# A change to a kernel

A Trainium2 kernel in raw Bass. Each change is traced through the code before it is run; then its result is given, and at the end why.

## The inputs

The reference program's inputs, by name, type and shape:

~~~text
x: float32 [1024, 512]
src: int32 [16384]
dst: int32 [16384]
L0_gnn_W: float32 [512, 512]
L0_gnn_b: float32 [512]
L0_ffn_router_w: float32 [512, 8]
L0_ffn_router_b: float32 [8]
L0_ffn_w1: float32 [8, 512, 1024]
L0_ffn_b1: float32 [8, 1024]
L0_ffn_wg: float32 [8, 1024, 1024]
L0_ffn_bg: float32 [8, 1024]
L0_ffn_wv: float32 [8, 1024, 1024]
L0_ffn_bv: float32 [8, 1024]
L0_ffn_w2: float32 [8, 1024, 512]
L0_ffn_b2: float32 [8, 512]
L1_gnn_wc: float32 [512, 512]
L1_gnn_wn: float32 [512, 512]
L1_gnn_bias: float32 [512]
L1_ffn_Wr: float32 [512, 8]
L1_ffn_br: float32 [8]
L1_ffn_W1: float32 [8, 512, 256]
L1_ffn_W2: float32 [8, 512, 256]
L1_ffn_W3: float32 [8, 256, 512]
~~~

## The kernel

This version passes the check below. Parts that the changes do not touch are left out, as marked.

~~~python
import concourse.bass as bass
from concourse import mybir
from contextlib import ExitStack
def gnn_moe_two_layer_kernel(
    nc, x, src, dst, gnn0_w, gnn0_b, router0_w, router0_b, w1, b1, wg, bg, wv, bv, w2, b2,
    wc, wn, gnn1_b, router1_w, router1_b, e1_w1, e1_w2, e1_w3, out,
):
    f32, bf16, f16, i32 = mybir.dt.float32, mybir.dt.bfloat16, mybir.dt.float16, mybir.dt.int32
    ALU = mybir.AluOpType
    ACT = mybir.ActivationFunctionType
    AX = mybir.AxisListType.X
    ds = bass.ds
    P = 128
    T, D = x.shape
    NT = T // P
    DK = D // P
    EDGES = src.shape[0]
    CG = 4
    NG = EDGES // (CG * P)
    E, _, H = w1.shape
    HK = H // P
    HALF = 512
    H1 = e1_w1.shape[2]
    HK1 = H1 // P
    SLOTS0 = 2 * T // P + E
    SLOTS1 = T // P + E
# ... lines 27 to 31 left out
    PIECE = 1024
    W1P, WGP, WVP, W2P = DK * H // PIECE, HK * H // PIECE, HK * H // PIECE, HK * D // PIECE
    UPP, DOWNP = W1P + WGP, WVP + W2P
    EP = UPP + DOWNP
    RING = 4
    ctx = ExitStack()
    with ctx:
        def sb(name, shape, dt=f32):
            return ctx.enter_context(nc.sbuf_tensor(name, shape, dt))
        def sem(name):
            return ctx.enter_context(nc.semaphore(name))
        def dram(name, shape, dt=f32):
            return nc.dram_tensor(name, shape, dt, kind="Internal").ap()
        counts_d = dram("edge_counts", [2, NT, P, T], f16)
        x_saved = dram("x_saved", [T, D])
        slots0_x = dram("slots0_x", [SLOTS0 * P, D])
        slots0_y = dram("slots0_y", [SLOTS0 * P, D])
# ... lines 49 to 55 stand in the diff
            for m in shape:
                n *= m
            words = n if dt in (f32, i32) else n // 2
            v = R[:, at:at + words]
            if dt != f32:
                v = v.bitcast(dt)
            if len(shape) == 2:
                v = v.rearrange("p (a b) -> p a b", a=shape[0])
            if len(shape) == 3:
                v = v.rearrange("p (a b c) -> p a b c", a=shape[0], b=shape[1])
# ... lines 66 to 74 stand in the diff
        AT = wv_flat[:, 0:NT * T // 2].bitcast(f16).rearrange("p (t s) -> p t s", t=NT)
        split_flat = wv_flat[:, NT * T // 2:NT * T // 2 + NT * D].bitcast(f16)
        XA = split_flat[:, 0:NT * D].rearrange("p (i d) -> p i d", i=NT)
        XB = split_flat[:, NT * D:2 * NT * D].rearrange("p (i d) -> p i d", i=NT)
        w2_flat = U_flat[:, (DOWN + WVP) * PIECE:(DOWN + DOWNP) * PIECE]
        MT = w2_flat.rearrange("p (k t) -> p k t", k=DK)
        XNT = w2_flat.rearrange("p (i k t) -> p i k t", i=NT, k=DK)
        ct_stage = region(0, 2, T)
        ca_stage = region(2048, 2, T, dt=f16)
        cb_stage = split_flat[:, 0:2 * T].rearrange("p (a s) -> p a s", a=2)
        oh_src = w2_flat[:, 0:NOH * CG * T // 2].bitcast(bf16).rearrange("p (a b n) -> p a b n", a=NOH, b=CG)
        oh_dst = region(3072, NOH, CG, P, dt=bf16)
        edges_T = region(3584, 2, CG, NG)
        b1_rows = region(3840, P)[0:E * HK]
        zero_b = region(4352, HALF, dt=bf16)
        edges_i = region(0, 2, CG * P, dt=i32)[0:NG]
        edges_f = region(1024, 2, CG * P)[0:NG]
# ... lines 92 to 100 stand in the diff
        eps_t = sb("eps_t", [P, 1])
        tile_lo = sb("tile_lo", [P, NT])
        chunk_up = sb("chunk_up", [P, 1])
        chunk_down = sb("chunk_down", [P, 1])
        e_key = sb("e_key", [P, NT, E])
        e_idx = sb("e_idx", [P, NT, E])
        k128 = sb("k128", [P, E, 8])
        before = sb("before", [P, E, E])
# ... lines 109 to 112 left out
        rtab = sb("rtab", [1, 2 * E + 1], i32)
# ... lines 114 to 118 left out
        slot_cmp = region(8192, SLOTS1 + 1, E)
        sm = sb("sm", [P, 8, NT])
# ... lines 121 to 125 left out
        dinv_ab = sb("dinv_ab", [P, NT, 2], f16)
# ... lines 127 to 138 left out
        dest_i = sb("dest_i", [P, 2, NT], i32)
        PS = ctx.enter_context(nc.psum_tensor("PS", [P, 8, HALF], f32))
        dve_own, act_own, pool_own, pe_own = sem("dve_own"), sem("act_own"), sem("pool_own"), sem("pe_own")
        own_count = {}
        def after(eng, own, ins):
            own_count[id(own)] = own_count.get(id(own), 0) + 1
            ins.then_inc(own, 1)
# ... lines 146 to 152 stand in the diff
        x_moved = sem("x_moved")
        consts_ready = sem("consts_ready")
        oh_free = [sem(f"oh_free{t}") for t in range(NT)]
        oh_ready = [sem(f"oh_ready{t}") for t in range(NT)]
# ... lines 157 to 164 stand in the diff
            def _(sp):
                sp.dma_start(edges_i[:, 0, :], src.rearrange("(k e) -> k e", e=CG * P)).then_inc(edges_in, 16)
                sp.dma_start(edges_i[:, 1, :], dst.rearrange("(k e) -> k e", e=CG * P)).then_inc(edges_in, 16)
                sp.dma_start(W_raw, gnn0_w.rearrange("(o p) d -> p o d", p=P)).then_inc(gnn0_in, 16)
                sp.dma_start(b1_rows[:, :], b1.rearrange("e (j p) -> (e j) p", p=P)).then_inc(gnn0_in, 16)
                sp.dma_start(X[:, :, :], x.rearrange("(i p) d -> p i d", p=P)).then_inc(x_in, 16)
                sp.dma_start(bias_bc, gnn0_b.rearrange("(a d) -> a d", a=1).broadcast_to([P, D])).then_inc(gnn0_in, 16)
# ... lines 172 to 176 left out
                zeros = zero_b.bitcast(f32).rearrange("p (a d) -> p a d", a=1)
                for slots, n in ((slots0_x, SLOTS0), (slots1_x, SLOTS1)):
                    sp.dma_start(slots.rearrange("(p s) d -> p (s d)", p=P).rearrange("p (m c) -> p m c", c=D // 2),
                                 zeros.broadcast_to([P, 2 * n, D // 2])).then_inc(zeros_out, 16)
                for t in range(NT):
                    sp.wait_ge(counts_copied, t + 1)
                    sp.dma_start(counts_d[0, t], ca_stage[:, t % 2, :]).then_inc(counts_out[t % 2], 16)
# ... lines 184 to 191 stand in the diff
            @block.gpsimd
            def _(pool):
                def own(ins):
                    after(pool, pool_own, ins)
                own(nc.gpsimd.memset(ident[:, :], 0.0))
                own(nc.gpsimd.affine_select(out=ident[:, :], in_=ident[:, :], compare_op=ALU.not_equal, fill=1.0,
# ... lines 198 to 205 left out
                nc.gpsimd.iota(iota_h[:, :], [[1, T]], base=0, channel_multiplier=0,
# ... lines 207 to 224 left out
                own(nc.gpsimd.affine_select(out=last_tok[:, :], in_=last_tok[:, :], compare_op=ALU.not_equal, fill=1.0,
                                            base=-(T - 1), pattern=[[P, NT]], channel_multiplier=1))
# ... lines 227 to 237 left out
            def _(dve):
# ... lines 239 to 241 left out
                nc.vector.tensor_copy(edges_f[:, :, :], edges_i[:, :, :]).then_inc(edge_rows, 1)
                dve.wait_ge(edge_rows, 1)
# ... lines 244 to 251 left out
                nc.vector.tensor_scalar(sm[g, 4, :], sm[g, 1, :], chunk_up[g, 0:1], None, ALU.mult).then_inc(span, 1)
                dve.wait_ge(edge_T_ps, 1)
                nc.vector.tensor_copy(edges_T[:, :, :, :], PS[:, 0, 0:2 * CG * NG].rearrange("p (a b k) -> p a b k", a=2, b=CG)
                                      ).then_inc(edge_T_sb, 1)
                dve.wait_ge(span_ps, 1)
                own(nc.vector.tensor_reduce(sm[0:NT, 5, 0:1], PS[0:NT, 1, 0:NG], AX, ALU.max))
                own(nc.vector.tensor_reduce(sm[0:NT, 6, 0:1], PS[0:NT, 1, NG:2 * NG], AX, ALU.max))
# ... lines 259 to 266 stand in the diff
                for t in range(NT):
                    first = dve.value_load(etab[0:1, t:t + 1], min_val=0, max_val=NG - 1)
                    n = dve.value_load(etab[0:1, NT + t:NT + t + 1], min_val=1, max_val=NG)
                    with dve.Fori(0, n) as j:
                        k = nc.s_assert_within(first + j, 0, NG - 1,
                                               skip_runtime_bounds_check_because="a span ends at the last group")
                        dve.wait_ge(oh_free[t], j + 1)
                        buf = dve.snap(j % NOH)
                        for c in range(CG):
                            nc.vector.tensor_scalar(oh_dst[:, ds(buf, 1), c, :],
                                                    iota_h[:, t * P:(t + 1) * P].rearrange("p (a n) -> p a n", a=1),
                                                    edges_T[:, 1, c, ds(k, 1)], None, ALU.is_equal)
                            last = nc.vector.tensor_scalar(oh_src[:, ds(buf, 1), c, :],
                                                           iota_h[:, :].rearrange("p (a n) -> p a n", a=1),
                                                           edges_T[:, 0, c, ds(k, 1)], None, ALU.is_equal)
                        last.then_inc(oh_ready[t], 1)
            @block.tensor
            def _(pe):
                pe.wait_ge(consts_ready, 1)
                pe.wait_ge(edge_rows, 1)
                for m in range(2 * CG):
                    last = nc.tensor.transpose(PS[:, 0, m * NG:(m + 1) * NG], edges_f[:, m // CG, m % CG * P:(m % CG + 1) * P],
                                               ident[0:NG, 0:NG])
                last.then_inc(edge_T_ps, 1)
# ... lines 291 to 300 stand in the diff
                    if t >= 2:
                        pe.wait_ge(counts_copied, t - 1)
                    acc = [PS[:, 2 + 2 * (t % 2) + b, :] for b in range(2)]
                    for b in range(2):
                        last = nc.tensor.matmul(acc[b], zero_b[:, 0:P], zero_b[:, :], start=True, stop=False,
                                                skip_group_check=True)
                    last.then_inc(oh_free[t], NOH)
                    with pe.Fori(0, n) as j:
                        pe.wait_ge(oh_ready[t], j + 1)
                        buf = pe.snap(j % NOH)
                        for c in range(CG):
                            for b in range(2):
                                last = nc.tensor.matmul(acc[b], oh_dst[:, ds(buf, 1), c, :],
                                                        oh_src[:, ds(buf, 1), c, b * HALF:(b + 1) * HALF], start=False,
# ... lines 315 to 317 left out
            def _(act):
                act.wait_ge(etab_ready, 1)
                for t in range(NT):
                    n = act.value_load(etab[0:1, NT + t:NT + t + 1], min_val=1, max_val=NG)
# ... lines 322 to 335 left out
        stats0, std0 = sem("stats0"), sem("std0")
        deg_ps, deg_sb, dinv_ready = sem("deg_ps"), sem("deg_sb"), sem("dinv_ready")
        xn_ready, xa_ready = sem("xn_ready"), sem("xa_ready")
        wdeg_ps, xs_ready, mt_ps, mt_sb, out_ps, out_done = (
            sem(n) for n in "wdeg_ps xs_ready mt_ps mt_sb out_ps out_done".split())
        with nc.Block() as block:
            @block.tensor
            def _(pe):
# ... lines 344 to 363 left out
                for g in range(2 * DK):
# ... lines 365 to 369 left out
                    for m, part in enumerate((XA, XB)):
                        for c in range(NT):
                            last = nc.tensor.matmul(PS[:, 2 + g % 2, :], part[:, c, dk * P:(dk + 1) * P],
# ... lines 373 to 435 left out
        def spread(ap, *shape):
            return ap.rearrange("p (n a) -> p n a", a=1).broadcast_to(list(shape))
        def over_tiles(ap, *shape):
            return ap.rearrange("p (a m) -> p a m", a=1).broadcast_to(list(shape))
        class Norm:
            def __init__(self, n):
                self.stats, self.std, self.normed = sem(f"stats_{n}"), sem(f"std_{n}"), sem(f"normed_{n}")
                self.xnt_ps, self.xnt_sb = sem(f"xnt_ps_{n}"), sem(f"xnt_sb_{n}")
        class Routing(Norm):
            def __init__(self, n):
                super().__init__(n)
                self.logits_ps, self.exp_in, self.exp_out = sem(f"logits_ps_{n}"), sem(f"exp_in_{n}"), sem(f"exp_out_{n}")
                self.mask_ready, self.pos_ps, self.dest_ready = sem(f"mask_ready_{n}"), sem(f"pos_ps_{n}"), sem(f"dest_ready_{n}")
                self.pairs_ready, self.pairs_ps, self.scattered = sem(f"pairs_ready_{n}"), sem(f"pairs_ps_{n}"), sem(f"scattered_{n}")
# ... lines 450 to 461 left out
        def transposes_and_logits(pe, r, xnt, r_sb):
            for i in range(NT + 1):
# ... lines 464 to 471 left out
                if i >= 1 and r_sb is not None:
# ... lines 473 to 476 left out
            if r_sb is not None:
# ... lines 478 to 504 left out
        def slot_tables(own, dve, r, tab, hots):
# ... lines 506 to 514 left out
            for k, hot in enumerate(hots):
# ... lines 516 to 528 left out
        hT = region(0, 2, HK, P, dt=f16)
        gated = region(1024, H)
        h_whole = region(1024, HK, P)
        v_biased = region(2048, HALF)
        gT = region(2560, 2, HK, P, dt=f16)
        bg_bc = region(4096, H)
        bv_bc = region(5120, H)
        b2_bc = region(6144, D)
# ... lines 537 to 551 stand in the diff
        def split_high(piece, block):
            nc.scalar.activation(UH[:, block, 0, :], piece, ACT.Copy, scale=W_UP).then_inc(hi_done, 1)
        def split_low(piece, block):
            nc.vector.scalar_tensor_tensor(UH[:, block, 1, :], piece, W_UP, UH[:, block, 0, :], ALU.mult,
                                           ALU.subtract).then_inc(lo_done, 1)
        def row_bc(ap, n):
            return ap.rearrange("(a d) -> a d", a=1).broadcast_to([P, n])
        with nc.Block() as block:
            r0 = route[0]
            @block.sync
            def _(sp):
                sp.dma_start(x_saved.rearrange("(i p) d -> p i d", p=P), X[:, :, :]).then_inc(x_moved, 16)
                sp.dma_start(bg_bc, row_bc(bg[0], H)).then_inc(bias_in, 16)
                sp.dma_start(bv_bc, row_bc(bv[0], H)).then_inc(bias_in, 16)
                sp.dma_start(b2_bc, row_bc(b2[0], D)).then_inc(bias_in, 16)
# ... lines 567 to 573 stand in the diff
                    after(dve, dve_own, ins)
                norm_tiles(own, r0)
                norm_apply(own, dve, r0)
                dve.wait_ge(r_in, 64)
                dve.wait_ge(r0.logits_ps, 1)
                own(nc.vector.tensor_tensor(rt[:, 0], PS[:, 4, 0:NT * E].rearrange("p (i e) -> p i e", i=NT),
                                            over_tiles(rb_bc[:, :], P, NT, E), ALU.add))
# ... lines 581 to 588 left out
                nc.vector.tensor_tensor(oh_b[:, :, :], rt[:, 1], rt[:, 2], ALU.add).then_inc(r0.mask_ready, 1)
                slot_tables(own, dve, r0, rtab, [rt[:, 1], rt[:, 2]])
                for g in range(3):
                    nc.vector.tensor_scalar(split_at[0:1, g * E:g * E + E - 1], nexp[0:1, 0, 0:E - 1], -1.0, g + 1.0,
                                            ALU.add, ALU.min)
                    last = nc.vector.tensor_scalar(split_at[0:1, g * E + E - 1:g * E + E], nexp[0:1, 0, E - 1:E], 0.0,
                                                   float(SLOTS0), ALU.mult, ALU.add)
# ... lines 596 to 611 stand in the diff
                transposes_and_logits(pe, r0, XNT, rw_sb)
                positions(pe, r0)
            @block.gpsimd
            def _(pool):
                scatter(pool, r0, slots0_x, 2)
        (h_ps, xtr_ps, xT_high, xT_ready, h_biased, hT_high, hT_ready, g_ps, v_ps, g_biased, silu_done, v_ready,
         gated_ready, gtr_ps, gT_high, gT_ready, y_ps, y_free, y_sb, y_stored, xg_in) = (
            sem(n) for n in "h_ps xtr_ps xT_high xT_ready h_biased hT_high hT_ready g_ps v_ps g_biased silu_done "
                            "v_ready gated_ready gtr_ps gT_high gT_ready y_ps y_free y_sb y_stored xg_in".split())
        all_stored, counts_in = sem("all_stored"), sem("counts_in")
        y_filled = [sem(f"y_filled{i}") for i in range(2)]
        def slots_of(eng, tab, e):
            n = eng.value_load(tab[0:1, ds(e, 1)], min_val=1, max_val=NT)
            base = eng.value_load(tab[0:1, ds(E + e, 1)], min_val=0, max_val=SLOTS0 - 2)
# ... lines 626 to 665 stand in the diff
                sp.dma_start(X[:, :, :], x_saved.rearrange("(i p) d -> p i d", p=P)).then_inc(x_moved, 16)
            @block.gpsimd
            def _(pool):
                total = pool.value_load(rtab[0:1, 2 * E:2 * E + 1], min_val=E, max_val=SLOTS0 - 1)
                pool.dma_start(x_slot, slots0_x[0:P, :]).then_inc(xg_in, 16)
                with pool.Fori(1, total + 1) as s:
                    pool.wait_ge(xtr_ps, s)
                    pool.dma_start(x_slot, slots0_x[ds(s * P, P), :]).then_inc(xg_in, 16)
            @block.tensor
            def _(pe):
# ... lines 676 to 679 left out
                def product(out, pairs, start, stop):
                    for n, (left, right) in enumerate(pairs):
# ... lines 682 to 685 left out
                def gate_or_value(first, half, bank, done):
                    last = product(PS[:, bank, :], [
                        (lambda a, k=k: hT[:, a, k, :],
                         lambda b, k=k: UH[:, first + k, b, half * HALF:(half + 1) * HALF]) for k in range(HK)], True, True)
                    last.then_inc(done, 1)
                def gated_transposes(half):
                    for k in range(4):
                        at = half * HALF + k * P
                        last = nc.tensor.transpose(PS[:, half, k * P:(k + 1) * P], gated[:, at:at + P], ident[:, :])
                    last.then_inc(gtr_ps, 1)
                pe.wait_ge(xg_in, 16)
                x_transposes()
                with pe.Fori(0, E // 2) as pair:
# ... lines 699 to 712 stand in the diff
                            pe.wait_ge(xg_in, s * 16 + 32)
# ... lines 714 to 721 stand in the diff
                            pe.wait_ge(lo_done, e * EP + EP)
                            pe.wait_ge(gated_ready, s * 2 + 1)
                            gated_transposes(0)
                            pe.wait_ge(y_free, s + 1)
                            for half in range(2):
                                if half == 1:
                                    pe.wait_ge(gated_ready, s * 2 + 2)
                                    gated_transposes(1)
                                pe.wait_ge(gT_ready, s * 2 + 1 + half)
                                last = product(PS[:, 6, :], [
                                    (lambda a, k=k: gT[:, a, k, :],
# ... lines 733 to 745 stand in the diff
                    dve.wait_ge(xT_high, s + 1)
                    nc.vector.scalar_tensor_tensor(xT[:, 1, :, :], PS[:, 7, :].rearrange("p (k t) -> p k t", k=DK), SPLIT,
                                                   xT[:, 0, :, :], ALU.mult, ALU.subtract).then_inc(xT_ready, 1)
                dve.sem_inc(y_free, 1)
                low_of_x(0)
                with dve.Fori(0, E // 2) as pair:
                    for q in range(2):
                        e = pair * 2 + q
                        n, base = slots_of(dve, rtab, e)
# ... lines 755 to 761 stand in the diff
                                dve.wait_ge(h_ps, s * 2 + 1 + half)
                                bias = b1T[:, ds(e * HK + half * 4, 4)].rearrange("p (k a) -> p k a", a=1)
                                nc.vector.scalar_tensor_tensor(h_whole[:, 4 * half:4 * half + 4, :],
                                                               PS[:, half, :].rearrange("p (k t) -> p k t", k=4),
                                                               H_UP / (W_UP * SPLIT), bias.broadcast_to([P, 4, P]),
                                                               ALU.mult, ALU.add).then_inc(h_biased, 1)
                            for half in range(2):
                                k = slice(4 * half, 4 * half + 4)
                                dve.wait_ge(hT_high, s * 2 + 1 + half)
                                nc.vector.tensor_tensor(hT[:, 1, k, :], h_whole[:, k, :], hT[:, 0, k, :],
# ... lines 772 to 778 stand in the diff
                                dve.wait_ge(g_ps, s * 2 + 1 + half)
# ... lines 780 to 786 stand in the diff
                                dve.wait_ge(v_ps, s * 2 + 1 + half)
                                nc.vector.scalar_tensor_tensor(v_biased, PS[:, 4 + half, :], 1.0 / (W_UP * H_UP),
                                                               bv_bc[:, cols], ALU.mult, ALU.add).then_inc(v_ready, 1)
                                dve.wait_ge(v_ready, s * 2 + 1 + half)
                                dve.wait_ge(silu_done, s * 2 + 1 + half)
                                nc.vector.tensor_tensor(gated[:, cols], gated[:, cols], v_biased,
# ... lines 793 to 810 left out
            def _(act):
# ... lines 812 to 816 left out
                act.wait_ge(xtr_ps, 1)
                high_of_x()
                with act.Fori(0, E // 2) as pair:
                    for q in range(2):
                        e = pair * 2 + q
                        n, base = slots_of(act, rtab, e)
# ... lines 823 to 829 stand in the diff
                            for half in range(2):
                                act.wait_ge(h_biased, s * 2 + 1 + half)
                                k = slice(4 * half, 4 * half + 4)
                                nc.scalar.activation(hT[:, 0, k, :], h_whole[:, k, :], ACT.Copy).then_inc(hT_high, 1)
                            act.wait_ge(xtr_ps, s + 2)
# ... lines 835 to 847 stand in the diff
                                act.wait_ge(gtr_ps, s * 2 + 1 + half)
                                k = slice(4 * half, 4 * half + 4)
                                nc.scalar.activation(gT[:, 0, k, :], PS[:, half, :].rearrange("p (k t) -> p k t", k=4),
                                                     ACT.Copy, scale=G_UP).then_inc(gT_high, 1)
                            split_ahead(2)
                            act.wait_ge(y_sb, s + 1)
                            act.dma_start(slots0_y[ds(s * P, P), :], y_slot).then_inc(y_stored, 16)
# ... lines 855 to 864 stand in the diff
        W3 = U_flat[:, E * DK * 2 * H1:E * (DK * 2 * H1 + HK1 * D)].rearrange("p (e k d) -> p e k d", e=E, k=HK1)
        wc_sb = region(4096, DK, D)
        wn_sb = region(6144, DK, D)
        bias1_bc = region(8192, D)
        picked_in = [sem(f"picked_in{i}") for i in range(NT)]
        gnn1_in, mix1_in = (sem(n) for n in "gnn1_in mix1_in".split())
        indeg_ps, ut_ps, ut_sb, out1_ps, out1_done = (
            sem(n) for n in "indeg_ps ut_ps ut_sb out1_ps out1_done".split())
        mid = Norm("mid")
        zeros_ready = sem("zeros_ready")
        cb_ready, cb_ps, parts_ready, ut_part = (sem(n) for n in "cb_ready cb_ps parts_ready ut_part".split())
        parts_f = region(8704, P)
        zeros_f = region(8960, HALF // 2)
        zeros_h = region(8960, HALF, dt=bf16)
        with nc.Block() as block:
            @block.sync
            def _(sp):
                sp.dma_start(wc_sb, wc.rearrange("(k p) d -> p k d", p=P)).then_inc(gnn1_in, 16)
                sp.dma_start(wn_sb, wn.rearrange("(k p) d -> p k d", p=P)).then_inc(gnn1_in, 16)
                sp.dma_start(bias1_bc, row_bc(gnn1_b, D)).then_inc(gnn1_in, 16)
# ... lines 885 to 926 left out
            def _(pe):
# ... lines 928 to 938 left out
                n_parts = pe.value_load(parts[0:1, 0:1], min_val=1, max_val=2)
                pe.wait_ge(xs_ready, 2 * NT)
                for g in range(2 * DK):
# ... lines 942 to 946 left out
                    with pe.Fori(0, n_parts) as m:
                        for x_part in (XA1, XB1):
                            for c in range(NT):
                                last = nc.tensor.matmul(PS[:, 2 + g % 2, :], x_part[:, c, dk * P:(dk + 1) * P],
                                                        CAB[:, ds(m * NT + c, 1), rh * HALF:(rh + 1) * HALF], start=False,
# ... lines 952 to 983 left out
        with nc.Block() as block:
# ... lines 985 to 992 left out
            def _(dve):
# ... lines 994 to 1010 left out
                own(nc.vector.tensor_scalar(nexp[:, 0:2, :], nexp[:, 0:2, :], float(T), None, ALU.is_ge))
# ... lines 1012 to 1033 left out
            def _(act):
                norm_std(act, r1)
                xnt_copies(act, r1, XNT2)
# ... lines 1037 to 1039 left out
            def _(pe):
                transposes_and_logits(pe, r1, XNT2, rw1_sb)
# ... lines 1042 to 1044 left out
                for m, hot in enumerate((oh_b, oh2_b)):
# ... lines 1046 to 1053 left out
        x1_slot = region(4096, D)
        x1T = region(4608, DK, P)
        y1_slot = region(5120, D)
        left = region(5632, H1)
        act_in = region(5888, H1)
        act_out = region(6144, H1)
        aT = region(6400, HK1, P)
        (ab_ps, x1tr_ps, x1T_ready, left_ready, prod_ready, gelu_done, atr_ps, aT_ready, y1_ps, y1_free, y1_sb,
         y1_stored, x1_in) = (
            sem(n) for n in "ab_ps x1tr_ps x1T_ready left_ready prod_ready gelu_done atr_ps aT_ready y1_ps y1_free y1_sb "
                            "y1_stored x1_in".split())
        with nc.Block() as block:
            @block.sync
            def _(sp):
                total = sp.value_load(rtab1[0:1, 2 * E:2 * E + 1], min_val=E, max_val=SLOTS1 - 1)
                with sp.Fori(0, total) as s:
                    sp.sem_inc(y_filled[1], 16)
                with sp.Fori(total, SLOTS1) as s:
                    sp.dma_start(slots1_y[ds(s * P, P), :], slots1_x[ds(s * P, P), :]).then_inc(y_filled[1], 16)
                sp.wait_ge(y_filled[1], SLOTS1 * 16)
            @block.gpsimd
            def _(pool):
                total = pool.value_load(rtab1[0:1, 2 * E:2 * E + 1], min_val=E, max_val=SLOTS1 - 1)
                pool.dma_start(x1_slot, slots1_x[0:P, :]).then_inc(x1_in, 16)
                with pool.Fori(1, total + 1) as s:
                    pool.wait_ge(x1tr_ps, s)
                    pool.dma_start(x1_slot, slots1_x[ds(s * P, P), :]).then_inc(x1_in, 16)
            @block.tensor
            def _(pe):
# ... lines 1083 to 1086 left out
                def up(e, s):
                    for k in range(DK):
                        last = nc.tensor.matmul(PS[:, ds(s % 2 + 4, 1), :], x1T[:, k, :], W12[:, ds(e, 1), k, :],
# ... lines 1090 to 1096 left out
                total = pe.value_load(rtab1[0:1, 2 * E:2 * E + 1], min_val=E, max_val=SLOTS1 - 1)
                with pe.Fori(0, total) as s:
                    here = pe.value_load(expert_of[0:1, ds(s, 1)], min_val=0, max_val=E - 1)
                    ahead = pe.value_load(expert_of[0:1, ds(s + 1, 1)], min_val=0, max_val=E - 1)
# ... lines 1101 to 1110 left out
                    for k in range(HK1):
                        last = nc.tensor.matmul(PS[:, 2, :], aT[:, k, :], W3[:, ds(here, 1), k, :],
# ... lines 1113 to 1115 left out
            def _(dve):
                dve.sem_inc(y1_free, 1)
                total = dve.value_load(rtab1[0:1, 2 * E:2 * E + 1], min_val=E, max_val=SLOTS1 - 1)
# ... lines 1119 to 1122 left out
                with dve.Fori(0, total) as s:
                    dve.wait_ge(ab_ps, s + 1)
                    nc.vector.tensor_copy(left, PS[:, ds(s % 2 + 4, 1), 0:H1]).then_inc(left_ready, 1)
# ... lines 1126 to 1128 left out
                    nc.vector.tensor_tensor(act_in, PS[:, ds(s % 2 + 4, 1), H1:2 * H1], left, ALU.mult).then_inc(prod_ready, 1)
# ... lines 1130 to 1137 left out
            def _(act):
                act.sem_inc(y1_stored, 16)
                total = act.value_load(rtab1[0:1, 2 * E:2 * E + 1], min_val=E, max_val=SLOTS1 - 1)
                with act.Fori(0, total) as s:
# ... lines 1142 to 1144 left out
                    act.dma_start(slots1_y[ds(s * P, P), :], y1_slot).then_inc(y1_stored, 16)
                act.wait_ge(y1_stored, total * 16 + 16)
                act.sem_inc(all_stored, 1)
        final_x, stored = sem("final_x"), sem("stored")
# ... lines 1149 to 1175 left out
def kernel(**inputs):
# ... lines 1177 to 1186 left out
    for i, (shape, dtype) in enumerate(_OUTS):
# ... lines 1188 to 1193 left out
~~~

## The check

Each version is built for the chip and then run in the instruction-level simulator with its race detector on. The run must end, and the outputs must be finite and agree with the reference within bounds. A version can fail by a data race, a semaphore race, a deadlock, NaN or inf, wrong values, a read of memory that it has not written, or a refusal by the build. The simulator fills memory that was never written with NaN and refuses most reads of bytes that still belong to an earlier tile.

## Change 1, to the kernel above

~~~diff
--- before.py
+++ after.py
@@ -49,7 +49,7 @@
         slots1_x = dram("slots1_x", [SLOTS1 * P, D])
         slots1_y = dram("slots1_y", [SLOTS1 * P, D])
         X = sb("X", [P, NT, D])
-        U = sb("U", [P, 2 * UPP + DOWNP, PIECE])
+        U = sb("U", [P, 2 * UPP + 1 + DOWNP, PIECE])
         R = sb("R", [P, 9216])
         def region(at, *shape, dt=f32):
             n = 1
@@ -66,9 +66,20 @@
             return v
         U_flat = U[:, :, :].rearrange("p b c -> p (b c)")
         UH = U[:, :, :].bitcast(f16).rearrange("p b (a c) -> p b a c", a=2)
-        UP0, DOWN, UP1 = 0, UPP, UPP + DOWNP
+        UP0, UP1, DOWN = 0, UPP + 1, 2 * UPP + 1
         ring = X[:, :, :].rearrange("p i d -> p (i d)").rearrange("p (r c) -> p r c", r=RING)
-        raw0 = U[:, UP1:UP1 + UPP, :]
+        W1_AT, WG_AT = (UP0, UP1 + WGP), (UP0 + W1P, UP1)
+        def up_group(q, g):
+            n = UPP // 3
+            return (list(range(UP0 + g * n, UP0 + (g + 1) * n)), list(range(UP1 + UPP - 1 - g * n, UP1 + UPP - 1 - (g + 1) * n, -1)))[q]
+        def raw_piece(q, block):
+            return U[:, block + 1 - 2 * q, :]
+        def load_up(eng, q, g, e):
+            blocks = sorted(up_group(q, g))
+            w, first = (w1, blocks[0] - W1_AT[q]) if g == 0 else (wg, blocks[0] - WG_AT[q])
+            part = w[ds(e, 1), first * P:(first + len(blocks)) * P, :].rearrange("a (k p) c -> p (a k) c", p=P)
+            at = blocks[0] + 1 - 2 * q
+            eng.dma_start(U[:, at:at + len(blocks), :], part).then_inc(up_in[g], 16)
         half_flat = U_flat[:, 0:UPP * PIECE].bitcast(f16)
         CAB = half_flat[:, 0:2 * NT * T].rearrange("p (m s) -> p m s", s=T)
         wv_flat = U_flat[:, DOWN * PIECE:(DOWN + WVP) * PIECE]
@@ -92,9 +103,9 @@
         W_raw = region(4608, DK, D)
         WT = region(6656, DK, D)
         bias_bc = region(8704, D)
+        iota_h = region(6656, T, dt=f16)
         XN = region(0, NT, D)
         ident = sb("ident", [P, P])
-        iota_h = sb("iota_h", [P, T], f16)
         ones_b = sb("ones_b", [P, P], bf16)
         upper_b = sb("upper_b", [P, P], bf16)
         ones_f = sb("ones_f", [P, 1])
@@ -146,7 +157,7 @@
             eng.wait_ge(own, own_count[id(own)])
         edges_in, x_in, gnn0_in, r_in, zeros_out = (
             sem(n) for n in "edges_in x_in gnn0_in r_in zeros_out".split())
-        w1g_in = sem("w1g_in")
+        up_in = [sem(f"up_in{g}") for g in range(3)]
         ring_in = [sem(f"ring_in{i}") for i in range(RING)]
         hi_done, lo_done = sem("hi_done"), sem("lo_done")
         bias_in = sem("bias_in")
@@ -157,8 +168,8 @@
         counts_copied, at_ready = sem("counts_copied"), sem("at_ready")
         cb_made = sem("cb_made")
         counts_out = [sem(f"counts_out{i}") for i in range(2)]
-        edge_rows, edge_T_ps, edge_T_sb, span, span_ps, span_cols, span_row, etab_ready = (
-            sem(n) for n in "edge_rows edge_T_ps edge_T_sb span span_ps span_cols span_row etab_ready".split())
+        edge_rows, edge_T_ps, edge_T_sb, span, span_ps, etab_ready = (
+            sem(n) for n in "edge_rows edge_T_ps edge_T_sb span span_ps etab_ready".split())
         wt_ps, wt_sb = sem("wt_ps"), sem("wt_sb")
         with nc.Block() as block:
             @block.sync
@@ -184,8 +195,9 @@
                     sp.wait_ge(cb_made, t + 1)
                     sp.dma_start(counts_d[1, t], cb_stage[:, t % 2, :]).then_inc(counts_out[t % 2], 16)
                     if t == 0:
-                        sp.dma_start(raw0[:, 0:W1P, :], w1[0].rearrange("(k p) h -> p k h", p=P)).then_inc(w1g_in, 16)
-                        sp.dma_start(raw0[:, W1P:UPP, :], wg[0].rearrange("(k p) h -> p k h", p=P)).then_inc(w1g_in, 16)
+                        for e in range(2):
+                            for g in range(3):
+                                load_up(sp, e, g, e)
                 for i in range(2):
                     sp.wait_ge(counts_out[i], 32 * (NT // 2))
                 sp.wait_ge(zeros_out, 32)
@@ -259,8 +271,8 @@
                 own(nc.vector.tensor_scalar(sm[0:NT, 5, 0:1], sm[0:NT, 5, 0:1], -1.0, float(NG), ALU.mult, ALU.add))
                 own(nc.vector.tensor_scalar(sm[0:NT, 5, 0:1], sm[0:NT, 5, 0:1], float(NG - 1), None, ALU.min))
                 own(nc.vector.tensor_tensor(sm[0:NT, 6, 0:1], sm[0:NT, 6, 0:1], sm[0:NT, 5, 0:1], ALU.subtract))
-                nc.vector.tensor_scalar(sm[0:NT, 6, 0:1], sm[0:NT, 6, 0:1], 1.0, None, ALU.max).then_inc(span_cols, 1)
-                dve.wait_ge(span_row, 1)
+                nc.vector.tensor_scalar(sm[0:NT, 6, 0:1], sm[0:NT, 6, 0:1], 1.0, None, ALU.max).then_inc(span, 1)
+                dve.wait_ge(span_ps, 2)
                 nc.vector.tensor_copy(etab[0:1, :], PS[0:1, 1, 256:256 + 2 * NT]).then_inc(etab_ready, 1)
                 dve.wait_ge(etab_ready, 1)
                 dve.wait_ge(edge_T_sb, 1)
@@ -291,10 +303,10 @@
                 pe.wait_ge(span, 1)
                 nc.tensor.transpose(PS[0:NT, 1, 0:NG], sm[0:NG, 3, :], ident[0:NG, 0:NG])
                 nc.tensor.transpose(PS[0:NT, 1, NG:2 * NG], sm[0:NG, 4, :], ident[0:NG, 0:NG]).then_inc(span_ps, 1)
-                pe.wait_ge(span_cols, 1)
+                pe.wait_ge(span, 2)
                 nc.tensor.matmul(PS[0:1, 1, 256:256 + NT], sm[0:NT, 5, 0:1], ident[0:NT, 0:NT], start=True, stop=True)
                 nc.tensor.matmul(PS[0:1, 1, 256 + NT:256 + 2 * NT], sm[0:NT, 6, 0:1], ident[0:NT, 0:NT],
-                                 start=True, stop=True).then_inc(span_row, 1)
+                                 start=True, stop=True).then_inc(span_ps, 1)
                 pe.wait_ge(etab_ready, 1)
                 for t in range(NT):
                     n = pe.value_load(etab[0:1, NT + t:NT + t + 1], min_val=1, max_val=NG)
@@ -537,15 +549,8 @@
         x_slot = region(7680, D)
         xT = region(8192, 2, DK, P, dt=f16)
         y_slot = region(8704, D)
-        def load_piece(eng, e, i):
-            if i < WVP:
-                w, rows, first = wv, P, i
-            elif i < DOWNP:
-                w, rows, first = w2, 2 * P, i - WVP
-            elif i < DOWNP + W1P:
-                w, rows, first, e = w1, P, i - DOWNP, e + 1
-            else:
-                w, rows, first, e = wg, P, i - DOWNP - W1P, e + 1
+        def load_down(eng, e, i):
+            w, rows, first = (wv, P, i) if i < WVP else (w2, 2 * P, i - WVP)
             part = w[ds(e, 1), first * rows:(first + 1) * rows, :].rearrange("a (k p) c -> p (a k) c", p=P)
             to = ring[:, i % RING, :].rearrange("p (k c) -> p k c", k=rows // P)
             eng.dma_start(to, part).then_inc(ring_in[i % RING], 16)
@@ -567,7 +572,7 @@
                 sp.wait_ge(x_moved, 16)
                 sp.wait_ge(r0.normed, NT)
                 for i in range(RING):
-                    load_piece(sp, 0, i)
+                    load_down(sp, 0, i)
             @block.vector
             def _(dve):
                 def own(ins):
@@ -596,16 +601,19 @@
                 own(last)
                 for i in range(UPP):
                     dve.wait_ge(hi_done, i + 1)
-                    split_low(raw0[:, i, :], UP0 + i)
+                    split_low(raw_piece(0, UP0 + i), UP0 + i)
             @block.scalar
             def _(act):
                 norm_std(act, r0)
                 xnt_copies(act, r0, XNT)
                 act.wait_ge(r0.exp_in, 1)
                 nc.scalar.activation(rt[:, 2], rt[:, 1], ACT.Exp).then_inc(r0.exp_out, 1)
-                act.wait_ge(w1g_in, 32)
-                for i in range(UPP):
-                    split_high(raw0[:, i, :], UP0 + i)
+                for g in range(3):
+                    act.wait_ge(up_in[g], 32)
+                    for i in up_group(0, g):
+                        if i > UP0:
+                            act.wait_ge(lo_done, i - UP0)
+                        split_high(raw_piece(0, i), i)
             @block.tensor
             def _(pe):
                 pe.wait_ge(r_in, 64)
@@ -626,40 +634,43 @@
             return n, base
         def split_times(eng, e):
             return [eng.value_load(split_at[0:1, ds(g * E + e, 1)], min_val=0, max_val=SLOTS0) for g in range(3)]
-        AHEAD = [range(DOWNP, DOWNP + W1P), range(DOWNP + W1P, DOWNP + W1P + WGP // 2),
-                 range(DOWNP + W1P + WGP // 2, EP)]
-        def block_of(q, i):
-            return DOWN + i if i < DOWNP else (UP1, UP0)[q] + i - DOWNP
         with nc.Block() as block:
             @block.sync
             def _(sp):
-                def later_pieces(e, pieces):
+                def down_pieces(e, pieces):
                     for i in pieces:
-                        sp.wait_ge(lo_done, e * EP + (UPP + i - RING + 1))
-                        load_piece(sp, e, i)
+                        before_it = i - RING + 1 if i >= RING else i - RING + 1 + DOWNP - EP
+                        sp.wait_ge(lo_done, e * EP + (UPP + before_it))
+                        load_down(sp, e, i)
                 sp.wait_ge(xg_in, 16)
-                later_pieces(0, range(RING, EP))
+                down_pieces(0, range(RING, DOWNP))
                 total = sp.value_load(rtab[0:1, 2 * E:2 * E + 1], min_val=E, max_val=SLOTS0 - 1)
                 with sp.Fori(0, total) as s:
                     sp.sem_inc(y_filled[0], 16)
                 with sp.Fori(total, SLOTS0) as s:
                     sp.dma_start(slots0_y[ds(s * P, P), :], slots0_x[ds(s * P, P), :]).then_inc(y_filled[0], 16)
                 sp.wait_ge(y_filled[0], SLOTS0 * 16)
-                def down_weights(e, done):
-                    later_pieces(e, range(RING))
+                def load_expert(e, q, done):
+                    down_pieces(e, range(RING))
                     sp.wait_ge(g_biased, done * 2)
                     sp.dma_start(bg_bc, bg[ds(e, 1), :].broadcast_to([P, H])).then_inc(bias_in, 16)
                     sp.wait_ge(v_ready, done * 2)
                     sp.dma_start(bv_bc, bv[ds(e, 1), :].broadcast_to([P, H])).then_inc(bias_in, 16)
+                    if q is not None:
+                        load_up(sp, 1 - q, 0, e + 1)
                     sp.wait_ge(y_sb, done)
                     sp.dma_start(b2_bc, b2[ds(e, 1), :].broadcast_to([P, D])).then_inc(bias_in, 16)
-                    later_pieces(e, range(RING, DOWNP))
-                with sp.Fori(1, E - 1) as e:
-                    done = sp.value_load(rtab[0:1, ds(E + e, 1)], min_val=1, max_val=SLOTS0 - 2)
-                    down_weights(e, done)
-                    later_pieces(e, range(DOWNP, EP))
+                    down_pieces(e, range(RING, DOWNP))
+                    if q is not None:
+                        for g in (1, 2):
+                            load_up(sp, 1 - q, g, e + 1)
+                with sp.Fori(0, (E - 2) // 2) as pair:
+                    for q in (1, 0):
+                        e = pair * 2 + (2 - q)
+                        done = sp.value_load(rtab[0:1, ds(E + e, 1)], min_val=1, max_val=SLOTS0 - 2)
+                        load_expert(e, q, done)
                 done = sp.value_load(rtab[0:1, 2 * E - 1:2 * E], min_val=1, max_val=SLOTS0 - 2)
-                down_weights(E - 1, done)
+                load_expert(E - 1, None, done)
                 sp.wait_ge(v_ps, done * 2)
                 sp.dma_start(CAB, counts_d.rearrange("m t p s -> p (m t) s")).then_inc(counts_in, 16)
                 sp.wait_ge(lo_done, UPP + EP * (E - 1) + DOWNP)
@@ -699,14 +710,13 @@
                     for q in range(2):
                         e = pair * 2 + q
                         n, base = slots_of(pe, rtab, e)
-                        first = (UP0, UP1)[q]
                         with pe.Fori(0, n) as j:
                             s = base + j
                             pe.wait_ge(lo_done, e * EP + W1P)
                             pe.wait_ge(xT_ready, s + 1)
                             for m in range(HK):
                                 last = product(PS[:, m // 4, (m % 4) * P:(m % 4 + 1) * P], [
-                                    (lambda a, k=k: UH[:, first + k, a, m * P:(m + 1) * P],
+                                    (lambda a, k=k: UH[:, W1_AT[q] + k, a, m * P:(m + 1) * P],
                                      lambda b, k=k: xT[:, b, k, :]) for k in range(DK)], True, True)
                                 if m % 4 == 3:
                                     last.then_inc(h_ps, 1)
@@ -714,8 +724,8 @@
                             x_transposes()
                             pe.wait_ge(hT_ready, s * 2 + 2)
                             pe.wait_ge(lo_done, e * EP + UPP)
-                            gate_or_value(first + W1P, 0, 2, g_ps)
-                            gate_or_value(first + W1P, 1, 3, g_ps)
+                            gate_or_value(WG_AT[q], 0, 2, g_ps)
+                            gate_or_value(WG_AT[q], 1, 3, g_ps)
                             pe.wait_ge(lo_done, e * EP + UPP + WVP)
                             gate_or_value(DOWN, 0, 4, v_ps)
                             gate_or_value(DOWN, 1, 5, v_ps)
@@ -733,13 +743,23 @@
                                      lambda b, k=k: UH[:, DOWN + WVP + k // 2, b, k % 2 * D:(k % 2 + 1) * D])
                                     for k in range(4 * half, 4 * half + 4)], half == 0, half == 1)
                             last.then_inc(y_ps, 1)
-            def pieces_split(eng, split, q, e, pieces):
+            def high_of_down(act, e, pieces):
                 for i in pieces:
-                    if split is split_high:
-                        eng.wait_ge(ring_in[i % RING], e * (EP // RING * 16) + 16 * (i // RING + 1))
-                    else:
-                        eng.wait_ge(hi_done, e * EP + UPP + i + 1)
-                    split(ring[:, i % RING, :], block_of(q, i))
+                    act.wait_ge(ring_in[i % RING], e * (DOWNP // RING * 16) + 16 * (i // RING + 1))
+                    split_high(ring[:, i % RING, :], DOWN + i)
+            def low_of_down(dve, e, pieces):
+                for i in pieces:
+                    dve.wait_ge(hi_done, e * EP + (UPP + i + 1))
+                    split_low(ring[:, i % RING, :], DOWN + i)
+            def high_of_up(act, e, q, g):
+                act.wait_ge(up_in[g], e * 16 + 32)
+                for n, block in enumerate(up_group(1 - q, g)):
+                    act.wait_ge(lo_done, e * EP + (UPP + DOWNP + g * (UPP // 3) + n))
+                    split_high(raw_piece(1 - q, block), block)
+            def low_of_up(dve, e, q, g):
+                for n, block in enumerate(up_group(1 - q, g)):
+                    dve.wait_ge(hi_done, e * EP + (UPP + DOWNP + g * (UPP // 3) + n + 1))
+                    split_low(raw_piece(1 - q, block), block)
             @block.vector
             def _(dve):
                 def low_of_x(s):
@@ -755,7 +775,7 @@
                         times = split_times(dve, e)
                         def split_ahead(g):
                             with dve.If(j == times[g]):
-                                pieces_split(dve, split_low, q, e, AHEAD[g])
+                                low_of_up(dve, e, q, g)
                         with dve.Fori(0, n) as j:
                             s = base + j
                             for half in range(2):
@@ -772,7 +792,7 @@
                                                         ALU.subtract).then_inc(hT_ready, 1)
                             low_of_x(s + 1)
                             with dve.If(j < 1):
-                                pieces_split(dve, split_low, q, e, range(WVP))
+                                low_of_down(dve, e, range(WVP))
                             dve.wait_ge(bias_in, e * 48 + 48)
                             for half in range(2):
                                 cols = slice(half * HALF, (half + 1) * HALF)
@@ -780,7 +800,7 @@
                                 nc.vector.scalar_tensor_tensor(gated[:, cols], PS[:, 2 + half, :], 1.0 / (W_UP * H_UP),
                                                                bg_bc[:, cols], ALU.mult, ALU.add).then_inc(g_biased, 1)
                             with dve.If(j < 1):
-                                pieces_split(dve, split_low, q, e, range(WVP, DOWNP))
+                                low_of_down(dve, e, range(WVP, DOWNP))
                             split_ahead(0)
                             for half in range(2):
                                 cols = slice(half * HALF, (half + 1) * HALF)
@@ -823,7 +843,7 @@
                         times = split_times(act, e)
                         def split_ahead(g):
                             with act.If(j == times[g]):
-                                pieces_split(act, split_high, q, e, AHEAD[g])
+                                high_of_up(act, e, q, g)
                         with act.Fori(0, n) as j:
                             s = nc.s_assert_within(base + j, 0, SLOTS0 - 2,
                                                    skip_runtime_bounds_check_because="the slots in use are fewer")
@@ -835,13 +855,13 @@
                             high_of_x()
                             with act.If(j < 1):
                                 act.wait_ge(hT_ready, s * 2 + 2)
-                                pieces_split(act, split_high, q, e, range(WVP))
+                                high_of_down(act, e, range(WVP))
                             for half in range(2):
                                 cols = slice(half * HALF, (half + 1) * HALF)
                                 act.wait_ge(g_biased, s * 2 + 1 + half)
                                 nc.scalar.activation(gated[:, cols], gated[:, cols], ACT.Silu).then_inc(silu_done, 1)
                             with act.If(j < 1):
-                                pieces_split(act, split_high, q, e, range(WVP, DOWNP))
+                                high_of_down(act, e, range(WVP, DOWNP))
                             split_ahead(0)
                             split_ahead(1)
                             for half in range(2):
@@ -855,10 +875,10 @@
                 total = act.value_load(rtab[0:1, 2 * E:2 * E + 1], min_val=E, max_val=SLOTS0 - 1)
                 act.wait_ge(y_stored, total * 16 + 16)
                 act.sem_inc(all_stored, 1)
-        w1_flat = U_flat[:, UP1 * PIECE:UP1 * PIECE + 2 * NT * D]
+        w1_flat = U_flat[:, DOWN * PIECE:DOWN * PIECE + 2 * NT * D]
         picked = w1_flat.rearrange("p (i k d) -> p i k d", i=NT, k=2)
         XNT1 = w1_flat[:, 0:NT * D].rearrange("p (i k t) -> p i k t", i=NT, k=DK)
-        XNT2 = U_flat[:, UP1 * PIECE + 2 * NT * D:UP1 * PIECE + 3 * NT * D].rearrange("p (i k t) -> p i k t", i=NT, k=DK)
+        XNT2 = U_flat[:, DOWN * PIECE + 2 * NT * D:DOWN * PIECE + 3 * NT * D].rearrange("p (i k t) -> p i k t", i=NT, k=DK)
         XA1 = half_flat[:, 2 * NT * T:2 * NT * T + NT * D].rearrange("p (i d) -> p i d", i=NT)
         XB1 = half_flat[:, 2 * NT * T + NT * D:2 * NT * T + 2 * NT * D].rearrange("p (i d) -> p i d", i=NT)
         W12 = U_flat[:, 0:E * DK * 2 * H1].rearrange("p (e k h) -> p e k h", e=E, k=DK)
~~~

### Trace

1. The diff, in order.
 - `U` grows by one block, and `UP0, UP1, DOWN` become `0, UPP + 1, 2 * UPP + 1`. `raw0` goes. `W1_AT`, `WG_AT`, `up_group`, `raw_piece` and `load_up` arrive.
 - `iota_h` moves into `R` at word 6656.
 - `w1g_in` becomes `up_in[0..2]`. `span_cols` and `span_row` merge into `span` and `span_ps`.
 - SP's first block loads the up weights of experts 0 and 1.
 - DVE and PE waits become `span_ps` 2 and `span` 2.
 - `load_piece` becomes `load_down`, and the ring carries down pieces only.
 - ACT and DVE split expert 0 through `raw_piece`.
 - SP's expert loop is rewritten as `load_expert`, and PE takes `W1_AT[q]` and `WG_AT[q]`.
 - Four split helpers replace `pieces_split`.
 - `picked`, `XNT1` and `XNT2` move to `DOWN`.

2. Sizes. `rh * HALF` over two halves gives T = 1024, so NT = 8. `x_slot` runs from 7680 to 8192, so D = 512 and DK = 4. Two halves of 512 give H = 1024 and HK = 8. Then W1P = 4, WGP = 8, WVP = 8, W2P = 4, UPP = 12, DOWNP = 12, EP = 24. `U` has 37 blocks: UP0 is 0..11, block 12 is spare, UP1 is 13..24, DOWN is 25..36. Growth is 4 KiB for `U` less 2 KiB for `iota_h`. Other allocations are left out, so no total can be formed.

3. `up_group` by hand, with n = 4. For q = 0 the groups are 0..3, 4..7, 8..11. For q = 1 they are 24..21, 20..17, 16..13. W1 for q = 1 is at 13 + 8 = 21, so `blocks[0] - W1_AT[1]` is 0 in group 0. Group 1 gives 17 - 13 = 4 and group 2 gives 13 - 13 = 0 into `wg`. For q = 0, groups 1 and 2 give 0 and 4. Every weight row has a home, so the indices agree with PE's `W1_AT[q] + k` and `WG_AT[q]`.

4. Where does the raw data land? `at = blocks[0] + 1 - 2 * q`.
 - q = 0: group 0 writes U[1:5], group 1 U[5:9], group 2 U[9:13].
 - q = 1: group 0 writes U[20:24], group 1 U[16:20], group 2 has blocks[0] = 13, so at = 12 and it writes U[12:16].
 Both parities use block 12: it holds the raw piece of block 11 for q = 0 and of block 13 for q = 1. Can both be live together?

5. The first loads, issued at t == 0: `for e in range(2):` / `for g in range(3):` / `load_up(sp, e, g, e)`. The third is expert 0, group 2, writing U[9:13]. The sixth is expert 1, group 2, writing U[12:16]. Both write all 4 KiB per partition of block 12. SP issues no wait between them; each only increments `up_in[2]` by 16. Does one queue order them? The Trainium skill's DMA page says two DMAs through the same engine are not ordered, and that an earlier one may not have finished writing when a later one completes. Nothing else stands between them: an unordered write after write to block 12.

6. Could a reader of expert 0's piece come before the second write? ACT does `act.wait_ge(up_in[g], 32)`, so for g = 2 it waits for both DMAs, then reads `raw_piece(0, 11)`, which is block 12. Both writes therefore come before the only reads. Even in issue order, block 12 then holds expert 1's `wg` rows 0..127, where expert 0 needs rows 896..1023. The values would be wrong as well, since no order lets both pieces survive. The conflict stays open.

7. Is the steady state also exposed? For e = 1, q = 1, `load_expert` loads expert 2 into U[1:5] after `v_ready` reaches `done * 2`; expert 0's products have used those weights. Groups 1 and 2, block 12 included, come after `down_pieces(e, range(RING, DOWNP))`, whose last wait, i = 11, is `lo_done` 24 + 12 + 8 = 44. Expert 1's raw pieces are all split at 36, so block 12 is free. For e = 2, q = 0, the last wait is 68, past expert 2's 60. Only the initial pair collides.

8. In-place splitting. For q = 0, `split_high` on block i writes block i, holding raw piece i - 1. `act.wait_ge(lo_done, i - UP0)` makes DVE finish i pieces first, which closes it. For q = 1 the order descends: expert 1's first piece writes block 24 and reads 23; piece n waits `lo_done` 24 + 4g + n, so block 23 is written only after its raw data is used. Closed.

9. Counts. `up_in[g]` holds 32 after the initial pair and gains 16 per later expert, matching `e * 16 + 32`. `ring_in` has three uses of each slot per expert: `DOWNP // RING * 16` = 48, and the first wait is 16. For expert 1, i = 0, `before_it` = 0 - 4 + 1 + 12 - 24 = -15, so the wait is 24 + 12 - 15 = 21: 12 up pieces and 9 down pieces, so slot 0's piece 8 has been read. Closed.

10. `span` and `span_ps`: PE waits `span` 1 and DVE adds the second increment only after `span_ps` 1. DVE then waits `span_ps` 2, which PE adds only after `span` 2. Each wait has a single possible sequence.

11. `iota_h` takes words 6656..7167 of `R`. `W_raw` ends at 6656 and `WT` begins there. The WT writers are left out; printed PE lines of the first block show no W transposes. The one-hot readers are in that block. No printed access conflicts.

12. Late tenants: `picked` and the others need 12 blocks, 12 × 1024 = 3·NT·D words, from DOWN to block 36, so they fit. `CAB` covers blocks 0..7; the last expert has q = 1, and expert E - 2 is finished by `v_ps` `done * 2`.

13. The forecast rests on step 5: SP issues two DMA writes to block 12 with nothing between them, whatever the routing data. The race detector should report that before the corrupted `wg` piece of step 6 can reach an output. Wrong values rank second, should the detector take one queue as ordered; lack of space is a small remainder.

Verdict before the run: it fails with a data race (chance of passing: 4 in 100).

### Result

The version failed with a data race.

~~~text
RaceCondition: Single-core race (core 0)
WRITE(U) without proper synchronization with prior op WRITE(U) that updates up_in2 to 16, but this WRITE only waited on up_in2 >= 0. Both are SDMA packets (numbered per (queue, engine) ring, over the whole run, in the order their producers registered them): prior is packets on HWDGE queue of SP (qSPDynamicHW) engines 0,1,2,3,4,5,6,7,8,9,10,11,12,13,14,15 (#16 on engine 0); current is packets on HWDGE queue of SP (qSPDynamicHW) engines 0,1,2,3,4,5,6,7,8,9,10,11,12,13,14,15 (#19 on engine 0): same ring (engine 0), but no packet from #16 up to (not including) #19 carries DMB or WB, and a bit on t [cut]
Prior Instruction I-71 :  SP DMACopy out=[dt.float32@U_set+9216:[[37888, 128], [1024, 4], [1, 1024]]] in=[dt.float32@in_L0_ffn_wg_dram_set+524288:[[1024, 128], [131072, 4], [1, 1024]]] queue=qSPDynamicHW mode=Copy oob_is_err=True cce_op=AluOpType.bypass single_packet=False ant_dge_precooked=True  update:S[up_in2]+=16
Current Instruction I-74 :  SP DMACopy out=[dt.float32@U_set+12288:[[37888, 128], [1024, 4], [1, 1024]]] in=[dt.float32@in_L0_ffn_wg_dram_set+1048576:[[1024, 128], [131072, 4], [1, 1024]]] queue=qSPDynamicHW mode=Copy oob_is_err=True cce_op=AluOpType.bypass single_packet=False ant_dge_precooked=True  update:S[up_in2]+=16
~~~

## Trying a fix

Step 5 found this. Prior I-71, up_in2 to 16, writes words 9216 to 13311, blocks 9 to 12; current I-74 starts at word 12288, block 12. Step 6 adds that waiting for arrival is insufficient: the second load must follow lo_done UPP, while ACT's expert 0 wait becomes 16.

~~~diff
--- before.py
+++ after.py
@@ -197,5 +197,5 @@
                     if t == 0:
                         for e in range(2):
-                            for g in range(3):
+                            for g in range(3 - e):
                                 load_up(sp, e, g, e)
                 for i in range(2):
@@ -574,4 +574,6 @@
                 for i in range(RING):
                     load_down(sp, 0, i)
+                sp.wait_ge(lo_done, UPP)
+                load_up(sp, 1, 2, 1)
             @block.vector
             def _(dve):
@@ -610,5 +612,5 @@
                 nc.scalar.activation(rt[:, 2], rt[:, 1], ACT.Exp).then_inc(r0.exp_out, 1)
                 for g in range(3):
-                    act.wait_ge(up_in[g], 32)
+                    act.wait_ge(up_in[g], 16 if g == 2 else 32)
                     for i in up_group(0, g):
                         if i > UP0:
~~~

SP reloads block 12 only after DVE's twelfth split, which also follows ACT's reads and its wait for 16. The later total of up_in[2] stays 32, and SP's new wait depends on no later SP load. Remaining risks are the new in-place waits against left-out DVE calls of split_ahead, and left-out users of iota_h or WT. These keep the forecast below certainty. Chance of passing: 77 in 100.

The patched version passed the check.

The run confirms that the three hunks together clear the race in the simulator; the patched version was not run on a chip, and no hunk was tested alone. The patch cures the fault. It gives up the overlap of expert 1's group 2 load with the first block and expert 0's splits. SP's next block, after the first wait of `down_pieces(0, range(RING, DOWNP))`, which is `UPP + 1`, was another place for that load (not run).

## Why change 1 failed

The rule comes from the Trainium skill's DMA page: writes of two DMAs on one queue are not ordered, and the later one needs a wait that follows the earlier one's completion. Before the change `raw0` held only expert 0's pieces, and expert 1's came through the ring behind `lo_done` waits.

A chip would be harmed: ACT waits for both loads before reading, so block 12 cannot keep expert 0's `wg` rows unless the later-issued write lands first, and then expert 1's rows 0 to 127 are lost (not run).

The trace in hindsight. The forecast was right. Steps 5 and 6 decided it, and both hold; the row length of 37888 words in the message confirms the 37 blocks of step 2. Step 11 leans on left-out lines for the WT writers. The patched version keeps the `iota_h` move, the merged `span` and `span_ps` and the new `ring_in` counts, so its pass settles those doubts for the simulator. The overwritten piece of step 6 is gone too, because a reader now stands between the two loads.

To carry over. When two buffers are laid out around one shared spare block, work out each load's first and last block for both parities, and check that the prologue, not only the steady loop, waits for the first tenant's readers before it issues the second load.
